# A change to a kernel

A Trainium2 kernel in raw Bass. Each change is traced through the code before it is run; then its result is given, and at the end why.

## The inputs

The reference program's inputs, by name, type and shape:

~~~text
L0_attn_x: float32 [8, 512, 128]
L0_attn_W_write: float32 [128, 128]
L0_attn_W_gate: float32 [1, 128]
L0_attn_W_out: float32 [128, 128]
L0_attn_W_beta: float32 [1, 128]
L0_attn_W_alpha: float32 [1, 128]
L0_attn_dt_bias: float32 [1]
L0_attn_A_log: float32 [1]
L0_ffn_Wqkv: float32 [6, 128, 3072]
L0_ffn_q_scale: float32 [6, 64]
L0_ffn_k_scale: float32 [6, 64]
L0_ffn_Wo: float32 [6, 1024, 128]
L0_ffn_ln_g: float32 [6, 128]
L0_ffn_ln_b: float32 [6, 128]
L0_ffn_W1: float32 [6, 128, 682]
L0_ffn_b1: float32 [6, 682]
L0_ffn_W2: float32 [6, 341, 128]
L0_ffn_b2: float32 [6, 128]
L1_attn_wq: float32 [128, 1, 128]
L1_attn_wk: float32 [128, 1, 128]
L1_attn_wv: float32 [128, 1, 128]
L1_attn_wo: float32 [1, 128, 128]
L1_ffn_Wg: float32 [128, 8]
L1_ffn_bg: float32 [8]
L1_ffn_W1: float32 [8, 128, 512]
L1_ffn_b1: float32 [8, 512]
L1_ffn_W2: float32 [8, 512, 128]
L1_ffn_b2: float32 [8, 128]
L2_attn_Wqk: float32 [128, 128]
L2_attn_bqk: float32 [128]
L2_attn_Wv: float32 [128, 128]
L2_attn_bv: float32 [128]
L2_attn_gamma: float32 [2, 128]
L2_attn_beta: float32 [2, 128]
L2_attn_rel_emb: float32 [32, 1]
L2_ffn_router_w: float32 [128, 8]
L2_ffn_router_b: float32 [8]
L2_ffn_W1: float32 [8, 128, 512]
L2_ffn_b1: float32 [8, 512]
L2_ffn_W2: float32 [8, 512, 128]
L2_ffn_b2: float32 [8, 128]
L3_attn_Wq: float32 [128, 128]
L3_attn_bq: float32 [128]
L3_attn_Wk: float32 [128, 128]
L3_attn_bk: float32 [128]
L3_attn_Wv: float32 [128, 128]
L3_attn_bv: float32 [128]
L3_attn_Wo: float32 [128, 128]
L3_attn_bo: float32 [128]
L3_ffn_Wg: float32 [8, 128]
L3_ffn_W1: float32 [8, 128, 512]
L3_ffn_b1: float32 [8, 512]
L3_ffn_W2: float32 [8, 512, 128]
L3_ffn_b2: float32 [8, 128]
~~~

## The kernel

This version passes the check below. Parts that the changes do not touch are left out, as marked.

~~~python
import math
import numpy as np
import concourse.bass as bass
from concourse import mybir
from contextlib import ExitStack
F32 = mybir.dt.float32
F32R = mybir.dt.float32r
BF16 = mybir.dt.bfloat16
ALU = mybir.AluOpType
ACT = mybir.ActivationFunctionType
AX = mybir.AxisListType.X
P = 128
SEQS = 8
TOKENS = 512
TILES = TOKENS // P
LN_EPS = 1e-5
NEVER = -3.0e38
# ... lines 18 to 21 left out
    def sb(self, name, shape, dtype=F32):
        return self.ctx.enter_context(self.nc.sbuf_tensor(f"{self.name}_{name}", shape, dtype))
# ... lines 24 to 53 left out
            def tile(i, t):
                return g.X[:, bass.ds(pair * 2 + (i - 2), 1), t * P:(t + 1) * P]
# ... lines 56 to 103 left out
def moe_phase(nc, g, name, w, gelu, top2):
    E, FC = 8, 4
    def body(ph):
# ... lines 107 to 146 left out
        gelu_done = ph.sem("gelu_done")
        y_done = ph.sem("y_done")
        y_added = ph.sem("y_added")
# ... lines 150 to 315 left out
def softmax_attention_phase(nc, g, name, w, causal_only):
    rope = causal_only
    def body(ph):
# ... lines 319 to 340 left out
        probs_t = ph.sb("probs_t", [P, 2, TOKENS])
        neg_max = ph.sb("neg_max", [P, TILES])
        row_sum = ph.sb("row_sum", [P, TILES])
        inv_sum = ph.sb("inv_sum", [P, TILES])
# ... lines 345 to 355 left out
        def keys(t):
            return t + 1 if causal_only else TILES
        norm = Normaliser(nc, ph, g, score_ps)
        with nc.Block() as block:
# ... lines 360 to 403 left out
            def _(pe):
# ... lines 405 to 409 left out
                with pe.Fori(1, SEQS + 1) as s:
                    def scores(t):
# ... lines 412 to 424 left out
                    nc.tensor.matmul(turn_ps[:], wv[:], xs[:], start=True, stop=True).then_inc(q["v_projected"], 1)
# ... lines 426 to 506 left out
                        nc.vector.tensor_reduce(neg_max[:, t:t + 1], masked[:, t % 2, 0:n], AX, ALU.max, negate=True).then_inc(q["max_ready"], 1)
# ... lines 508 to 512 left out
def chunk_attention_phase(nc, g, name, w):
    PAIRS = SEQS // 2
    SPAN = 2 * P - 1
    def body(ph):
# ... lines 517 to 536 left out
        probs_t = ph.sb("probs_t", [P, 2, TOKENS])
        top = ph.sb("top", [P, 2, TILES])
# ... lines 539 to 552 left out
        with nc.Block() as block:
# ... lines 554 to 602 left out
                        nc.tensor.matmul(a_ps[i][:], wqk[:], xs[:, i], start=True, stop=True).then_inc(q["qk_projected"], 1)
# ... lines 604 to 629 left out
            def _(dve):
# ... lines 631 to 637 left out
                with dve.Fori(1, PAIRS + 1) as pair:
# ... lines 639 to 651 left out
                    for i in range(2):
# ... lines 653 to 656 left out
                        nc.vector.tensor_reduce(top[:, i], tiles(masked, i), AX, ALU.max).then_inc(q["max_ready"], 1)
                        dve.wait_ge(q["max_ready"], at(i))
                        nc.vector.tensor_tensor(tiles(masked, i), tiles(masked, i), spread(top, i), ALU.subtract).then_inc(q["centred"], 1)
                    for i in range(2):
                        dve.wait_ge(q["probs_ready"], at(i))
                        nc.vector.tensor_reduce(total[:, i], tiles(probs, i), AX, ALU.add).then_inc(q["sum_ready"], 1)
                        dve.wait_ge(q["sum_ready"], at(i))
                        nc.vector.reciprocal(inv[:, i], total[:, i]).then_inc(q["inv_ready"], 1)
                    for i in range(2):
                        dve.wait_ge(q["inv_ready"], at(i))
                        dve.wait_ge(q["out_done"], at(i) + 2)
                        for t in range(TILES):
                            xt = g.X[:, bass.ds(pair * 2 + (i - 2), 1), t * P:(t + 1) * P].rearrange("p a t -> p (a t)")
                            last = nc.vector.scalar_tensor_tensor(xt, o_ps[i][:, t * P:(t + 1) * P], inv[:, i, t:t + 1], xt, ALU.mult, ALU.add)
# ... lines 671 to 689 stand in the diff
        wqkv_hi, wqkv_lo = (sb(n, [P, 3 * INNER], F32R) for n in ("wqkv_hi", "wqkv_lo"))
        ys_hi, ys_lo = (sb(n, [P, 2, TOKENS], F32R) for n in ("ys_hi", "ys_lo"))
        wo = sb("wo", [P, CH, P])
# ... lines 693 to 695 left out
        ln = sb("ln", [P, 3])
        scales = sb("scales", [P, 2, LAYERS, HD])
# ... lines 698 to 704 stand in the diff
        sines = sb("sines", [P, 2 * INNER])
        normed = sb("normed", [P, 2 * INNER])
        norm2 = sb("norm2", [P, 2 * HEADS])
        norm2c = sb("norm2c", [P, 2 * HEADS])
# ... lines 709 to 720 stand in the diff
        stats = sb("stats", [P, TILES, 6])
        mean_var = sb("mean_var", [P, TILES, 2])
        var_eps = sb("var_eps", [P, TILES])
        rstd = sb("rstd", [P, TILES])
        y_hat = sb("y_hat", [P, TOKENS])
        xn = sb("xn", [P, TOKENS])
# ... lines 727 to 735 stand in the diff
                   "ys_hi_ready": 1, "y_tok_ready": 1, "xn_ready": 1, "gelu_done": 3,
                   "stats_ready": 1, "aggregated": 1, "var_ready": 1, "y_hat_ready": 1, "prod_ready": 3, "seq_done": 1,
                   "ys_ready": 1, "rstd_ready": 1}
        q = {k: ph.sem(k) for k in (*per_tile, *per_seq)}
        consts_loaded, wqkv_loaded, wo_loaded, ffn_loaded = (ph.sem(k) for k in ("consts_loaded", "wqkv_loaded", "wo_loaded", "ffn_loaded"))
        vals_loaded = [ph.sem(f"vals_loaded{i}") for i in range(2)]
        split_hi, split_lo = ph.sem("split_hi"), ph.sem("split_lo")
        masks_ready, tables_ready, pads_ready = ph.sem("masks_ready"), ph.sem("tables_ready"), ph.sem("pads_ready")
# ... lines 744 to 750 left out
        def credit(eng, made):
            for k in made:
                eng.sem_inc(q[k], per_tile[k] * TILES if k in per_tile else per_seq[k] * 2)
        def tile(key, m, k=None):
            c = per_tile[key]
            return (m + TILES) * c + (c if k is None else k)
# ... lines 757 to 771 stand in the diff
            return buf[:, a * INNER:(a + 1) * INNER].rearrange("p (h d) -> p h d", d=HD)
        norm = Normaliser(nc, ph, g, [bank[:, 0, :], bank[:, 1, :]], rot[:].rearrange("p (i t) -> p i t", i=4)[:, 0:2])
        with nc.Block() as block:
            @block.sync
            def _(sp):
                sp.dma_start(base[:], w["rotary"]).then_inc(consts_loaded, 16)
                sp.dma_start(band[:], w["band"]).then_inc(consts_loaded, 16)
                for i, key in enumerate(("q_scale", "k_scale")):
                    sp.dma_start(scales[:, i].rearrange("p l d -> p (l d)"), w[key].rearrange("l d -> (l d)").partition_broadcast(P)).then_inc(consts_loaded, 16)
# ... lines 781 to 783 left out
                def load_wo(layer):
                    sp.wait_ge(q["wo_done"], tile("wo_done", layer * PER_LAYER - 1))
                    sp.dma_start(wo[:], w["Wo"][layer].rearrange("(c p) d -> p c d", p=P)).then_inc(wo_loaded, 16)
                def load_ffn(layer):
                    sp.wait_ge(q["seq_done"], seq("seq_done", layer * SEQS - 1))
# ... lines 789 to 791 left out
                    for i, key in enumerate(("ln_g", "ln_b", "b2")):
                        sp.dma_start(ln[:, i:i + 1], w[key][layer].unsqueeze(1)).then_inc(ffn_loaded, 16)
                    for side in range(2):
# ... lines 795 to 797 left out
                        sp.dma_start(b1[0:HIDDEN - 2 * P, 3 * side + 2:3 * side + 3], w["b1"][layer, at + 2 * P:at + HIDDEN].unsqueeze(1)).then_inc(ffn_loaded, 16)
                    sp.nop().then_inc(ffn_loaded, 16)
                def window_values(m):
# ... lines 801 to 811 stand in the diff
                for k in range(-2, ALL + 8):
                    layer, at = k // PER_LAYER, k % PER_LAYER
                    if is_tile(k + 1):
# ... lines 815 to 822 left out
            def _(pe):
                norm.tensor(pe)
                credit(pe, PE_MADE)
                pe.wait_ge(pads_ready, 2)
# ... lines 827 to 830 left out
                def ys_of(m):
                    cols = slice(m % TILES * P, (m % TILES + 1) * P)
# ... lines 833 to 868 stand in the diff
                    last.then_inc(q["v_projected"], 1)
                def project_qk(m, a, k):
                    if m % TILES == 0 and a == 0:
# ... lines 872 to 928 stand in the diff
                    last.then_inc(q["wo_done"], 1)
# ... lines 930 to 936 stand in the diff
                        for odd in range(2):
                            rows = slice(HD * odd, HD * odd + HD)
# ... lines 939 to 945 stand in the diff
                    last.then_inc(q["ffn_back"], 1)
# ... lines 947 to 964 stand in the diff
                    last.then_inc(q["w2_done"], 1)
# ... lines 966 to 982 stand in the diff
                    if is_tile(k - 1):
                        turn_out(k - 1, k)
                    if is_tile(k):
# ... lines 986 to 989 left out
                        ffn_a(n - 2, k)
# ... lines 991 to 999 stand in the diff
            def _(act):
                norm.scalar(act)
                credit(act, ACT_MADE)
                def split_weights(layer, part):
                    cols = slice(part * INNER, (part + 1) * INNER)
                    act.wait_ge(wqkv_loaded, 16 * (layer + 1))
                    if part < 2:
                        act.wait_ge(q["qk_projected"], tile("qk_projected", layer * PER_LAYER - 1))
                    else:
                        act.wait_ge(q["v_projected"], tile("v_projected", layer * PER_LAYER - 1))
                    nc.scalar.copy(wqkv_hi[:, cols], stage[:, cols]).then_inc(split_hi, 1)
                def read_sequence(n):
                    s = n % SEQS
                    if n >= SEQS:
                        act.wait_ge(q["seq_done"], seq("seq_done", n - SEQS))
# ... lines 1015 to 1040 stand in the diff
                    c0 = BACK + m % TILES * P
                    dst = q_t[:] if a == 0 else k_t[:, :, c0:c0 + P]
                    nc.scalar.copy(dst, two(QK_TURN[a]).rearrange("p (c t) -> p c t", t=P)).then_inc(q["qkt_copied"], 1)
                def copy_out(m):
                    act.wait_ge(q["out_turned"], tile("out_turned", m))
                    act.wait_ge(q["wo_done"], tile("wo_done", m - 1))
                    nc.scalar.copy(att_t[:].rearrange("p c t -> p (c t)"), two(OUT_TURN)).then_inc(q["out_copied"], 1)
                def copy_turned(n):
                    act.wait_ge(q["ffn_turned"], seq("ffn_turned", n))
                    act.wait_ge(q["y_hat_ready"], seq("y_hat_ready", n - 1))
# ... lines 1051 to 1053 left out
                    last.then_inc(q["y_tok_ready"], 1)
                def scale_norm(n):
                    act.wait_ge(ffn_loaded, FFN_LOADS * (n // SEQS + 1))
                    act.wait_ge(q["ffn_back"], seq("ffn_back", n))
                    act.wait_ge(q["a_done"], seq("a_done", n - 1))
                    nc.scalar.activation(xn[:], bank[:, FFN_BACK, :], ACT.Identity, bias=ln[:, 1:2], scale=ln[:, 0:1]).then_inc(q["xn_ready"], 1)
                def gelus(n):
                    nc.scalar.activation(table_pick[:, 1:2], table_pick[:, 0:1], ACT.Gelu)
                    act.wait_ge(q["w2_done"], seq("w2_done", n - 1))
                    for i, (h0, hn) in enumerate(HCH):
                        act.wait_ge(q["gate_done"], seq("gate_done", n, i + 1))
                        nc.scalar.activation(gates[0:hn, i, :], bank[0:hn, FFN_HIDDEN[i], :], ACT.Gelu, bias=b1[0:hn, 3 + i:4 + i]).then_inc(q["gelu_done"], 1)
                    nc.scalar.activation(table_pick[:, 2:3], table_pick[:, 0:1], ACT.Exp)
                act.wait_ge(pads_ready, 2)
                for part in range(3):
                    split_weights(0, part)
                read_sequence(0)
# ... lines 1071 to 1089 stand in the diff
                    if is_tile(k - 1):
                        copy_out(k - 1)
# ... lines 1092 to 1102 left out
                    if is_tile(k + 2) and (k + 2) % PER_LAYER == 0 and k > 0:
                        split_weights((k + 2) // PER_LAYER, 2)
            @block.gpsimd
# ... lines 1106 to 1113 stand in the diff
                    pool.wait_ge(q["ys_hi_ready"], seq("ys_hi_ready", n))
                    nc.gpsimd.tensor_tensor(ys_lo[0:HD, n % 2, :], g.XHP[0:HD, s, 1:], ys_hi[0:HD, n % 2, :].bitcast(F32), ALU.subtract)
                    nc.gpsimd.tensor_tensor(ys_lo[HD:P, n % 2, :], g.XHP[HD:P, s, 0:TOKENS], ys_hi[HD:P, n % 2, :].bitcast(F32),
                                            ALU.subtract).then_inc(q["ys_ready"], 1)
                    pool.wait_ge(q["ys_ready"], seq("ys_ready", n))
                def rotate(m, a):
                    pool.wait_ge(q["products_ready"], tile("products_ready", m, a + 1))
# ... lines 1121 to 1126 left out
                    pool.wait_ge(q["norms_guarded"], tile("norms_guarded", m, a + 1))
# ... lines 1128 to 1147 left out
            def _(dve):
                norm.vector(dve)
                nc.vector.memset(table_pick[:], 0.0)
# ... lines 1151 to 1157 stand in the diff
                            return scales[:, a, layer:layer + 1, cols].to_broadcast([P, TILES, width])
                        nc.vector.tensor_tensor(table[:, :, 2 * a, :], base[:, :, 2 * a, :], scale_of(slice(0, 64), 64), ALU.mult)
                        nc.vector.tensor_tensor(table[:, :, 2 * a + 1, 32:64], base[:, :, 2 * a + 1, 0:32], scale_of(slice(32, 64), 32), ALU.mult)
                        last = nc.vector.tensor_tensor(table[:, :, 2 * a + 1, 0:32], base[:, :, 2 * a + 1, 32:64], scale_of(slice(0, 32), 32), ALU.mult)
                    last.then_inc(tables_ready, 1)
                def split_weights(layer, part):
# ... lines 1164 to 1178 stand in the diff
                    dve.wait_ge(q["qk_turned"], tile("qk_turned", m - 1, a + 1))
                    nc.vector.tensor_tensor(of_heads(normed, a), of_heads(rot, a), inv_norm[:, a * HEADS:(a + 1) * HEADS].unsqueeze(2).to_broadcast([P, HEADS, HD]),
                                            ALU.mult).then_inc(q["qk_normed"], 1)
                def products(m, a):
                    if m % PER_LAYER == 0 and a == 0:
                        dve.wait_ge(tables_ready, m // PER_LAYER + 1)
                    dve.wait_ge(q["squared"], tile("squared", m, a + 1))
                    dve.wait_ge(q["qk_normed"], tile("qk_normed", m - 1, a + 1))
                    src = two(QK[a]).rearrange("p (h d) -> p h d", d=HD)
                    for out, row in ((rot, 2 * a), (sines, 2 * a + 1)):
                        last = nc.vector.tensor_tensor(of_heads(out, a), src, table[:, m % TILES, row, :].unsqueeze(1).to_broadcast([P, HEADS, HD]), ALU.mult)
                    last.then_inc(q["products_ready"], 1)
                def sum_squares(m, a):
                    cols = slice(a * HEADS, (a + 1) * HEADS)
                    nc.vector.tensor_reduce(norm2[:, cols], of_heads(squares, a), AX, ALU.add).then_inc(q["norms_ready"], 1)
# ... lines 1194 to 1210 stand in the diff
                    dve.wait_ge(q["wo_done"], tile("wo_done", m))
                    y = g.XH[:, s, c0:c0 + P]
                    nc.vector.tensor_tensor(y, bank[:, WO_BANK, 0:P], y, ALU.add).then_inc(q["y_added"], 1)
                def ffn_stats(n):
                    dve.wait_ge(q["y_tok_ready"], seq("y_tok_ready", n))
# ... lines 1216 to 1218 left out
                    dve.wait_ge(q["stats_ready"], seq("stats_ready", n))
# ... lines 1220 to 1222 left out
                    dve.wait_ge(q["aggregated"], seq("aggregated", n))
# ... lines 1224 to 1231 left out
                def ffn_products(n):
                    for i, (h0, hn) in enumerate(HCH):
                        dve.wait_ge(q["gelu_done"], seq("gelu_done", n, i + 1))
                        dve.wait_ge(q["a_done"], seq("a_done", n, i + 1))
                        nc.vector.scalar_tensor_tensor(gates[0:hn, i, :], bank[0:hn, FFN_HIDDEN[i], :], b1[0:hn, i:i + 1], gates[0:hn, i, :],
                                                       ALU.add, ALU.mult).then_inc(q["prod_ready"], 1)
                def ffn_add(n):
                    s = n % SEQS
                    dve.wait_ge(q["w2_done"], seq("w2_done", n))
                    nc.vector.scalar_tensor_tensor(g.XH[:, s, :], bank[:, FFN_OUT, :], ln[:, 2:3], g.XH[:, s, :], ALU.add, ALU.add).then_inc(q["seq_done"], 1)
                scale_tables(0)
                for part in range(3):
                    split_weights(0, part)
# ... lines 1245 to 1252 stand in the diff
                    if is_tile(k + 2):
                        products(k + 2, 0)
# ... lines 1255 to 1309 left out
def delta_rule_phase(nc, g, name, w):
    PAIRS, CHUNK, LEVELS = SEQS // 2, 64, 6
    CHUNKS = TOKENS // CHUNK
    def body(ph):
# ... lines 1314 to 1337 left out
        bank = [[ph.ps(f"bank{i}{k}", [P, TOKENS]) for k in range(4)] for i in range(2)]
# ... lines 1339 to 1347 left out
        count.update(t1_done=LEVELS, t1_ready=LEVELS - 1, u_done=LEVELS - 2, ut_done=LEVELS - 1, inv_ready=LEVELS, inv_t_ready=LEVELS, off_ready=LEVELS,
                     vs_done=CHUNKS, update_done=CHUNKS, v_new_ready=CHUNKS, state_ready=CHUNKS + 1)
# ... lines 1350 to 1352 left out
        loaded, weights_turned, weights_ready, rate_ready, pads_ready, wait_taken = (
# ... lines 1354 to 1362 left out
        def wait(eng, pair, key, i, k=1):
# ... lines 1364 to 1381 left out
        with nc.Block() as block:
# ... lines 1383 to 1391 left out
            def _(pe):
# ... lines 1393 to 1399 left out
                with pe.Fori(1, PAIRS + 1) as pair:
# ... lines 1401 to 1470 left out
                    for c in range(CHUNKS):
                        t, rows, own = c // 2, slice(CHUNK * (c % 2), CHUNK * (c % 2) + CHUNK), slice(c * CHUNK, (c + 1) * CHUNK)
# ... lines 1473 to 1491 left out
            def _(act):
# ... lines 1493 to 1499 left out
                with act.Fori(1, PAIRS + 1) as pair:
                    def copy(i, k, dst, key, done_key):
                        wait(act, pair, done_key, i)
                        done(nc.scalar.copy(dst, bank[i][k][:]), key, i)
# ... lines 1504 to 1568 left out
            def _(dve):
# ... lines 1570 to 1574 left out
                with dve.Fori(1, PAIRS + 1) as pair:
# ... lines 1576 to 1595 left out
                        done(nc.vector.scalar_tensor_tensor(sm["sp"][:, i], sm["u"][:, i], 0.0, sm["ln_u"][:, i], ALU.max, ALU.add), "sp_ready", i)
# ... lines 1597 to 1637 left out
                    for c in range(CHUNKS):
                        t, rows = c // 2, slice(CHUNK * (c % 2), CHUNK * (c % 2) + CHUNK)
# ... lines 1640 to 1659 left out
        def sb(name, shape):
            return ctx.enter_context(nc.sbuf_tensor(name, shape, F32))
# ... lines 1662 to 1664 left out
        self.ident = sb("ident", [P, P])
# ... lines 1666 to 1717 left out
def shape_constants():
    f = np.float32
    c = {"ident": np.eye(P, dtype=f), "rank8": np.tile(np.arange(8, 0, -1, dtype=f), (P, 1))}
# ... lines 1721 to 1728 left out
    half = np.arange(0, 64, 2, dtype=f)
    angle = np.arange(TOKENS, dtype=f)[:, None] * (f(1) / f(10000) ** (half / f(64)))[None]
    scale = ((half + f(25.6)) / f(89.6))[None] ** ((np.arange(TOKENS, dtype=f) - f(256)) / f(16))[:, None]
    angle, scale = np.tile(angle, 2).astype(np.float64), np.tile(scale, 2)
# ... lines 1733 to 1741 stand in the diff
    c["rope_cos"] = (np.concatenate([cos, cos, np.ones((64, TOKENS))]) * root).astype(f)
    c["rope_sin"] = (np.concatenate([sin, sin]) * root).astype(f)
# ... lines 1744 to 1764 left out
~~~

## The check

Each version is built for the chip and then run in the instruction-level simulator with its race detector on. The run must end, and the outputs must be finite and agree with the reference within bounds. A version can fail by a data race, a semaphore race, a deadlock, NaN or inf, wrong values, a read of memory that it has not written, or a refusal by the build. The simulator fills memory that was never written with NaN and refuses most reads of bytes that still belong to an earlier tile.

## Change 1, to the kernel above

~~~diff
--- before.py
+++ after.py
@@ -671,19 +671,19 @@
                         last.then_inc(q["x_added"], 1)
     run_phase(nc, name, body)
 def local_transformer_phase(nc, g, name, w):
-    LAYERS, HEADS, HD, BLOCK, WIN, BACK = 6, 16, 64, 64, 96, 32
+    LAYERS, HEADS, HD, BLOCK, WIN, BACK = 6, 16, 64, 32, 64, 32
     INNER = HEADS * HD
     CH = INNER // P
     HIDDEN = 341
     HCH = [(0, P), (P, P), (2 * P, HIDDEN - 2 * P)]
-    PV_HEADS = [(0, 6), (6, 12), (12, 16)]
+    BLOCKS = P // BLOCK
     RUNS = LAYERS * SEQS
     ALL = RUNS * TILES
     PER_LAYER = SEQS * TILES
-    SCORES, PROBS, QK_TURN = ((0, 1), (2, 3)), ((0, 1), (2, 3)), ((0, 1), (2, 3))
-    QK, VALUES, OUT_TURN = ((6, 7), (4, 5)), (4, 5), (6, 7)
-    WEIGHED, WO_BANK = (0, 1, 2), 3
-    FFN_TURN, FFN_BACK, FFN_HIDDEN, FFN_OUT = (6, 7), 6, (6, 7, 5), 5
+    SCORES, VALUES, PROBS, OUT_TURN = (0, 1), (2, 3), (0, 1), (2, 3)
+    QK, QK_TURN = ((4, 5), (6, 7)), ((2, 3), (0, 1))
+    WEIGHED, WO_BANK = ((4, 5), (0, 1)), 2
+    FFN_TURN, FFN_BACK, FFN_HIDDEN, FFN_OUT = (6, 7), 6, (6, 7, 3), 3
     def body(ph):
         sb = ph.sb
         stage = sb("stage", [P, 3 * INNER])
@@ -698,7 +698,7 @@
         base = sb("base", [P, TILES, 4, HD])
         table = sb("table", [P, TILES, 4, HD])
         band = sb("band", [P, 2, WIN])
-        band4 = sb("band4", [P, 2, 4, WIN], BF16)
+        band8 = sb("band8", [P, 2, CH, WIN], BF16)
         ident16 = sb("ident16", [P, P], BF16)
         squares = sb("squares", [P, 2 * INNER])
         rot = sb("rot", [P, 2 * INNER])
@@ -709,12 +709,12 @@
         inv_norm = sb("inv_norm", [P, 2 * HEADS])
         q_t = sb("q_t", [P, CH, P])
         k_t = sb("k_t", [P, CH, BACK + TOKENS])
-        scores = sb("scores", [P, HEADS, WIN])
-        top = sb("top", [P, HEADS])
-        probs_t = sb("probs_t", [WIN, HEADS, P])
-        v_tile = sb("v_tile", [P, HEADS, HD + 1])
-        vals = sb("vals", [WIN, 2, 2, HEADS, HD + 1])
-        inv_sum = sb("inv_sum", [P, HEADS])
+        scores = sb("scores", [P, CH, 2, WIN])
+        top = sb("top", [P, 2, CH])
+        probs_t = sb("probs_t", [P, CH, P])
+        v_tile = sb("v_tile", [P, 2, CH, HD + 1])
+        vals = sb("vals", [P, 2, BLOCKS, CH, HD + 1])
+        inv_sum = sb("inv_sum", [P, 2, 2, 4])
         att = sb("att", [P, INNER])
         att_t = sb("att_t", [P, CH, P])
         y_tok = sb("y_tok", [P, TOKENS])
@@ -727,9 +727,9 @@
         gates = sb("gates", [P, 3, TOKENS])
         table_pick = sb("table_pick", [P, 3])
         bank = ph.ps("bank", [P, 8, TOKENS])
-        per_tile = {"scores_done": 2, "v_projected": 1, "qk_projected": 2, "probs_turned": 2, "qk_turned": 2, "out_turned": 1, "pv_done": 3, "wo_done": 1,
-                    "exp_done": 2, "v_copied": 1, "squared": 2, "probs_t_ready": 2, "qkt_copied": 2, "out_copied": 1,
-                    "max_ready": 2, "centred": 2, "qk_normed": 2, "products_ready": 2, "norms_ready": 2, "norms_guarded": 2,
+        per_tile = {"scores_done": 1, "v_projected": 1, "qk_projected": 2, "probs_turned": 1, "qk_turned": 2, "out_turned": 1, "pv_done": 2, "wo_done": 1,
+                    "exp_done": 1, "v_copied": 1, "squared": 2, "probs_t_ready": 1, "qkt_copied": 2, "out_copied": 1,
+                    "max_ready": 1, "centred": 1, "qk_normed": 2, "products_ready": 2, "norms_ready": 2, "norms_guarded": 2,
                     "sums_inverted": 1, "att_ready": 1, "y_added": 1,
                     "rotated": 2, "inv_norms_ready": 2}
         per_seq = {"ffn_turned": 1, "ffn_back": 1, "gate_done": 3, "a_done": 3, "w2_done": 1,
@@ -757,15 +757,13 @@
         def seq(key, n, k=None):
             c = per_seq[key]
             return (n + 2) * c + (c if k is None else k)
-        def vals_at(m):
-            p = m % 2
-            return sum(32 + (16 if i % TILES else 0) for i in range(p, m + 1, 2))
+        def vals_at(m, seen):
+            own = sum(16 * 2 * BLOCKS for i in range(m % 2, m + 1, 2))
+            return own + sum(16 * 2 for i in range(1 - m % 2, seen + 1, 2) if (i + 1) % TILES)
         def is_tile(m):
             return 0 <= m < ALL
         def is_seq(n):
             return 0 <= n < RUNS
-        def place(h):
-            return 8 * (h // 8) + 4 * (h % 2) + (h % 8) // 2
         def two(banks):
             return bank[:, banks[0]:banks[1] + 1, :].rearrange("p a n -> p (a n)")
         def of_heads(buf, a):
@@ -801,11 +799,17 @@
                     p = m % 2
                     sp.wait_ge(q["v_copied"], tile("v_copied", m))
                     sp.wait_ge(q["pv_done"], tile("pv_done", m - 2))
-                    sp.dma_start(vals[BACK:WIN, p, 0], v_tile[0:BLOCK]).then_inc(vals_loaded[p], 16)
-                    sp.dma_start(vals[:, p, 1], v_tile[BACK:P]).then_inc(vals_loaded[p], 16)
+                    for odd in range(2):
+                        keys = HD * odd
+                        sp.dma_start(vals[keys + BACK:keys + WIN, p, 0], v_tile[0:BLOCK, odd]).then_inc(vals_loaded[p], 16)
+                        for b in range(1, BLOCKS):
+                            r0 = (b - 1) * BLOCK
+                            sp.dma_start(vals[keys:keys + WIN, p, b], v_tile[r0:r0 + WIN, odd]).then_inc(vals_loaded[p], 16)
                     if (m + 1) % TILES:
                         sp.wait_ge(q["pv_done"], tile("pv_done", m - 1))
-                        sp.dma_start(vals[0:BACK, 1 - p, 0], v_tile[P - BACK:P]).then_inc(vals_loaded[1 - p], 16)
+                        for odd in range(2):
+                            keys = HD * odd
+                            sp.dma_start(vals[keys:keys + BACK, 1 - p, 0], v_tile[P - BACK:P, odd]).then_inc(vals_loaded[1 - p], 16)
                 load_wqkv(0)
                 load_wo(0)
                 load_ffn(0)
@@ -833,36 +837,34 @@
                     return [y[:, m // TILES % 2, cols] for y in (ys_hi, ys_lo)]
                 def ffn_banks_read(k, banks):
                     n, t = k // TILES, k % TILES
-                    for key, m, parts in {0: [("prod_ready", n - 2, (6, 7, 5))], 1: [("y_tok_ready", n - 1, (6, 7)), ("seq_done", n - 2, (5,))],
-                                          2: [("xn_ready", n - 1, (6,))], 3: [("gelu_done", n - 1, (6, 7, 5))]}[t]:
+                    for key, m, parts in {0: [("prod_ready", n - 2, (6, 7, 3))], 1: [("y_tok_ready", n - 1, (6, 7)), ("seq_done", n - 2, (3,))],
+                                          2: [("xn_ready", n - 1, (6,))], 3: [("gelu_done", n - 1, (6, 7, 3))]}[t]:
                         if is_seq(m) and set(parts) & set(banks):
                             pe.wait_ge(q[key], seq(key, m))
-                def make_scores(m, half):
-                    if half == 0:
-                        pe.wait_ge(q["qkt_copied"], tile("qkt_copied", m))
-                        pe.wait_ge(q["att_ready"], tile("att_ready", m - 1))
-                    else:
-                        pe.wait_ge(q["y_added"], tile("y_added", m - 2))
+                def make_scores(m):
+                    pe.wait_ge(q["qkt_copied"], tile("qkt_copied", m))
+                    pe.wait_ge(q["att_ready"], tile("att_ready", m - 1))
                     t = m % TILES
                     for odd in range(2):
-                        nc.tensor.matmul(bank[:, SCORES[half][odd], 0:4 * WIN], ident16[:], band4[:, min(t, 1)].rearrange("p h k -> p (h k)"),
+                        nc.tensor.matmul(bank[:, SCORES[odd], :], ident16[:], band8[:, min(t, 1)].rearrange("p h k -> p (h k)"),
                                          start=True, stop=False, skip_group_check=True)
-                    for j in range(4):
-                        for odd in range(2):
-                            rows, c = slice(HD * odd, HD * odd + HD), 4 * half + j
-                            for b in range(2):
+                    for c in range(CH):
+                        for b in range(BLOCKS):
+                            for odd in range(2):
+                                rows = slice(HD * odd, HD * odd + HD)
                                 c0 = t * P + b * BLOCK
-                                last = nc.tensor.matmul(bank[b * BLOCK:(b + 1) * BLOCK, SCORES[half][odd], j * WIN:(j + 1) * WIN],
+                                last = nc.tensor.matmul(bank[b * BLOCK:(b + 1) * BLOCK, SCORES[odd], c * WIN:(c + 1) * WIN],
                                                         q_t[rows, c, b * BLOCK:(b + 1) * BLOCK], k_t[rows, c, c0:c0 + WIN],
-                                                        start=False, stop=True, skip_group_check=True)
+                                                        start=False, stop=True, skip_group_check=True, tile_position=(HD * odd, b * BLOCK))
                     last.then_inc(q["scores_done"], 1)
                 def project_v(m, k):
                     if m % TILES == 0:
                         pe.wait_ge(q["ys_ready"], seq("ys_ready", m // TILES))
                     if m % PER_LAYER == 0:
                         pe.wait_ge(split_lo, 3 * (m // PER_LAYER) + 3)
-                    pe.wait_ge(q["products_ready"], tile("products_ready", m))
-                    ffn_banks_read(k - 1, (5,))
+                    pe.wait_ge(q["y_added"], tile("y_added", k - 2))
+                    pe.wait_ge(q["qkt_copied"], tile("qkt_copied", m - 1, 1))
+                    ffn_banks_read(k - 1, (3,))
                     hi, lo = ys_of(m)
                     for i in range(2):
                         last = product(bank[:, VALUES[i], :], hi, lo, 2 * INNER + i * 512, 2 * INNER + (i + 1) * 512)
@@ -872,57 +874,59 @@
                         pe.wait_ge(q["ys_ready"], seq("ys_ready", m // TILES))
                     if m % PER_LAYER == 0:
                         pe.wait_ge(split_lo, 3 * (m // PER_LAYER) + 1 + a)
+                    pe.wait_ge(q["products_ready"], tile("products_ready", m - 1, a + 1))
                     if a == 0:
-                        pe.wait_ge(q["out_copied"], tile("out_copied", k - 2))
+                        pe.wait_ge(q["att_ready"], tile("att_ready", k - 1))
+                    else:
                         ffn_banks_read(k - 1, (6, 7))
-                    else:
-                        pe.wait_ge(q["v_copied"], tile("v_copied", m - 1))
                     hi, lo = ys_of(m)
                     for i in range(2):
                         c0 = a * INNER + i * 512
                         last = product(bank[:, QK[a][i], :], hi, lo, c0, c0 + 512)
                     last.then_inc(q["qk_projected"], 1)
-                def turn_probs(m, half):
-                    pe.wait_ge(q["exp_done"], tile("exp_done", m, half + 1))
-                    for j in range(8):
-                        last = nc.tensor.transpose(bank[0:WIN, PROBS[half][j // 4], j % 4 * P:(j % 4 + 1) * P], scores[:, 8 * half + j, :], g.ident[:])
+                def turn_probs(m):
+                    pe.wait_ge(q["exp_done"], tile("exp_done", m))
+                    for c in range(CH):
+                        last = nc.tensor.transpose(bank[:, PROBS[c // 4], c % 4 * P:(c % 4 + 1) * P], scores[:, c].rearrange("p a k -> p (a k)"), g.ident[:])
                     last.then_inc(q["probs_turned"], 1)
                 def turn_qk(m, a):
                     pe.wait_ge(q["qk_normed"], tile("qk_normed", m, a + 1))
-                    pe.wait_ge(q["probs_t_ready"], tile("probs_t_ready", m - 1, a + 1))
+                    if a == 0:
+                        pe.wait_ge(q["v_copied"], tile("v_copied", m))
+                    else:
+                        pe.wait_ge(q["probs_t_ready"], tile("probs_t_ready", m - 1))
                     for j in range(8):
                         last = nc.tensor.transpose(bank[:, QK_TURN[a][j // 4], j % 4 * P:(j % 4 + 1) * P], normed[:, (8 * a + j) * P:(8 * a + j + 1) * P], g.ident[:])
                     last.then_inc(q["qk_turned"], 1)
                 def turn_out(m, k):
                     pe.wait_ge(q["att_ready"], tile("att_ready", m))
-                    if is_tile(k + 2):
-                        pe.wait_ge(q["products_ready"], tile("products_ready", k + 2, 1))
+                    if is_tile(k + 1):
+                        pe.wait_ge(q["qkt_copied"], tile("qkt_copied", k + 1, 1))
                     else:
-                        pe.wait_ge(q["out_copied"], tile("out_copied", m - 1))
-                        ffn_banks_read(k - 1, (6, 7))
+                        pe.wait_ge(q["y_added"], tile("y_added", m - 1))
+                        ffn_banks_read(k - 1, (3,))
                     for j in range(CH):
                         last = nc.tensor.transpose(bank[:, OUT_TURN[j // 4], j % 4 * P:(j % 4 + 1) * P], att[:, j * P:(j + 1) * P], g.ident[:])
                     last.then_inc(q["out_turned"], 1)
                 def weigh_values(m):
-                    pe.wait_ge(vals_loaded[m % 2], vals_at(m))
-                    for i, (h0, h1) in enumerate(PV_HEADS):
-                        pe.wait_ge(q["probs_t_ready"], tile("probs_t_ready", m, 1 if h1 <= 8 else 2))
-                        if is_tile(m + 1):
-                            pe.wait_ge(q["qkt_copied"], tile("qkt_copied", m + 1, 1 if i < 2 else 2))
-                        for h in range(h0, h1):
-                            for b in range(2):
-                                last = nc.tensor.matmul(bank[b * BLOCK:(b + 1) * BLOCK, WEIGHED[i], (h - h0) * (HD + 1):(h - h0 + 1) * (HD + 1)],
-                                                        probs_t[:, place(h), b * BLOCK:(b + 1) * BLOCK], vals[:, m % 2, b, h, :], start=True, stop=True)
+                    pe.wait_ge(vals_loaded[m % 2], vals_at(m, m - 1))
+                    pe.wait_ge(q["probs_t_ready"], tile("probs_t_ready", m))
+                    for i in range(2):
+                        if i == 0 and is_tile(m + 2):
+                            pe.wait_ge(q["products_ready"], tile("products_ready", m + 2, 1))
+                        if i == 1 and is_tile(m + 1):
+                            pe.wait_ge(q["qkt_copied"], tile("qkt_copied", m + 1))
+                        for j in range(4):
+                            for b in range(BLOCKS):
+                                for odd in range(2):
+                                    rows, c = slice(HD * odd, HD * odd + HD), 4 * i + j
+                                    last = nc.tensor.matmul(bank[b * BLOCK:(b + 1) * BLOCK, WEIGHED[i][odd], j * (HD + 1):(j + 1) * (HD + 1)],
+                                                            probs_t[rows, c, b * BLOCK:(b + 1) * BLOCK], vals[rows, m % 2, b, c, :], start=True, stop=True,
+                                                            tile_position=(HD * odd, b * BLOCK))
                         last.then_inc(q["pv_done"], 1)
                 def project_out(m):
                     if m % PER_LAYER == 0:
                         pe.wait_ge(wo_loaded, 16 * (m // PER_LAYER + 1))
-                    if is_tile(m + 2):
-                        pe.wait_ge(q["qkt_copied"], tile("qkt_copied", m + 2))
-                    elif is_tile(m + 1):
-                        pe.wait_ge(q["probs_t_ready"], tile("probs_t_ready", m + 1))
-                    else:
-                        pe.wait_ge(q["y_added"], tile("y_added", m - 1))
                     pe.wait_ge(q["out_copied"], tile("out_copied", m))
                     for c in range(CH):
                         last = nc.tensor.matmul(bank[:, WO_BANK, 0:P], wo[:, c, :], att_t[:, c, :], start=(c == 0), stop=(c == CH - 1))
@@ -930,7 +934,8 @@
                 def after_qk(k):
                     if is_tile(k + 2):
                         pe.wait_ge(q["products_ready"], tile("products_ready", k + 2))
-                def ffn_turn(n):
+                def ffn_turn(n, k):
+                    after_qk(k)
                     pe.wait_ge(q["y_added"], tile("y_added", n * TILES + 3))
                     s = n % SEQS
                     for t in range(TILES):
@@ -939,7 +944,8 @@
                             c0 = t * P + 1 - odd
                             last = nc.tensor.transpose(bank[:, FFN_TURN[odd], t * HD:(t + 1) * HD], g.XHP[rows, s, c0:c0 + P], g.ident[rows, rows])
                     last.then_inc(q["ffn_turned"], 1)
-                def ffn_back(n):
+                def ffn_back(n, k):
+                    after_qk(k)
                     pe.wait_ge(q["y_hat_ready"], seq("y_hat_ready", n))
                     for t in range(TILES):
                         last = nc.tensor.transpose(bank[:, FFN_BACK, t * P:(t + 1) * P], y_hat[:, t * P:(t + 1) * P], g.ident[:])
@@ -947,18 +953,16 @@
                 def ffn_gate(n, k):
                     pe.wait_ge(q["xn_ready"], seq("xn_ready", n))
                     pe.wait_ge(ffn_loaded, FFN_LOADS * (n // SEQS + 1))
+                    after_qk(k)
+                    pe.wait_ge(q["seq_done"], seq("seq_done", n - 1))
                     for i, (h0, hn) in enumerate(HCH):
-                        if i == 2:
-                            after_qk(k)
                         nc.tensor.matmul(bank[0:hn, FFN_HIDDEN[i], :], w1[:, HIDDEN + h0:HIDDEN + h0 + hn], xn[:], start=True, stop=True).then_inc(q["gate_done"], 1)
                 def ffn_a(n, k):
+                    after_qk(k)
                     for i, (h0, hn) in enumerate(HCH):
                         pe.wait_ge(q["gelu_done"], seq("gelu_done", n, i + 1))
-                        if i == 2:
-                            after_qk(k)
                         nc.tensor.matmul(bank[0:hn, FFN_HIDDEN[i], :], w1[:, h0:h0 + hn], xn[:], start=True, stop=True).then_inc(q["a_done"], 1)
                 def ffn_out(n, k):
-                    after_qk(k)
                     pe.wait_ge(q["prod_ready"], seq("prod_ready", n))
                     for i, (h0, hn) in enumerate(HCH):
                         last = nc.tensor.matmul(bank[:, FFN_OUT, :], w2[0:hn, i, :], gates[0:hn, i, :], start=(i == 0), stop=(i == 2))
@@ -966,17 +970,14 @@
                 for k in range(-2, ALL + 8):
                     n, t = k // TILES, k % TILES
                     if is_tile(k):
-                        make_scores(k, 0)
-                        make_scores(k, 1)
+                        make_scores(k)
                     if is_tile(k + 1):
                         project_v(k + 1, k)
                     if is_tile(k + 2):
                         project_qk(k + 2, 0, k)
+                        project_qk(k + 2, 1, k)
                     if is_tile(k):
-                        turn_probs(k, 0)
-                        turn_probs(k, 1)
-                    if is_tile(k + 2):
-                        project_qk(k + 2, 1, k)
+                        turn_probs(k)
                     if is_tile(k + 1):
                         turn_qk(k + 1, 0)
                         turn_qk(k + 1, 1)
@@ -991,9 +992,9 @@
                     if t == 1 and is_seq(n - 2):
                         ffn_out(n - 2, k)
                     if t == 1 and is_seq(n - 1):
-                        ffn_turn(n - 1)
+                        ffn_turn(n - 1, k)
                     if t == 2 and is_seq(n - 1):
-                        ffn_back(n - 1)
+                        ffn_back(n - 1, k)
                     if t == 3 and is_seq(n - 1):
                         ffn_gate(n - 1, k)
             @block.scalar
@@ -1015,26 +1016,23 @@
                     act.wait_ge(q["v_projected"], tile("v_projected", (n - 1) * TILES - 1))
                     nc.scalar.copy(ys_hi[0:HD, n % 2, :], g.XHP[0:HD, s, 1:])
                     nc.scalar.copy(ys_hi[HD:P, n % 2, :], g.XHP[HD:P, s, 0:TOKENS]).then_inc(q["ys_hi_ready"], 1)
-                def exponentials(m, half):
-                    act.wait_ge(q["centred"], tile("centred", m, half + 1))
-                    nc.scalar.activation(scores[:, 8 * half:8 * half + 8, :], scores[:, 8 * half:8 * half + 8, :], ACT.Exp).then_inc(q["exp_done"], 1)
+                def exponentials(m):
+                    act.wait_ge(q["centred"], tile("centred", m))
+                    nc.scalar.activation(scores[:], scores[:], ACT.Exp).then_inc(q["exp_done"], 1)
                 def copy_v(m):
                     act.wait_ge(q["v_projected"], tile("v_projected", m))
-                    for p in range(2):
-                        seen = [i for i in range(m) if (i + 1) % TILES or i % 2 == p]
-                        if seen:
-                            act.wait_ge(vals_loaded[p], vals_back(p, m - 1))
-                    nc.scalar.copy(v_tile[:, :, 0:HD], two(VALUES).rearrange("p (h d) -> p h d", d=HD)).then_inc(q["v_copied"], 1)
-                def vals_back(p, m):
-                    return sum((32 if i % 2 == p else 0) + (16 if i % 2 != p and (i + 1) % TILES else 0) for i in range(m + 1))
+                    if m >= 1:
+                        act.wait_ge(vals_loaded[(m - 1) % 2], vals_at(m - 1, m - 2))
+                        act.wait_ge(vals_loaded[m % 2], vals_at(m - 2, m - 1))
+                    nc.scalar.copy(v_tile[:, :, :, 0:HD], two(VALUES).rearrange("p (c a d) -> p a c d", a=2, d=HD)).then_inc(q["v_copied"], 1)
                 def square(m, a):
                     act.wait_ge(q["qk_projected"], tile("qk_projected", m, a + 1))
                     act.wait_ge(q["norms_ready"], tile("norms_ready", m - 1, a + 1))
                     nc.scalar.activation(squares[:, a * INNER:(a + 1) * INNER], two(QK[a]), ACT.Square).then_inc(q["squared"], 1)
-                def copy_probs(m, half):
-                    act.wait_ge(q["probs_turned"], tile("probs_turned", m, half + 1))
+                def copy_probs(m):
+                    act.wait_ge(q["probs_turned"], tile("probs_turned", m))
                     act.wait_ge(q["pv_done"], tile("pv_done", m - 1))
-                    nc.scalar.copy(probs_t[:, 8 * half:8 * half + 8, :].rearrange("p h t -> p (h t)"), two(PROBS[half])[0:WIN]).then_inc(q["probs_t_ready"], 1)
+                    nc.scalar.copy(probs_t[:].rearrange("p c t -> p (c t)"), two(PROBS)).then_inc(q["probs_t_ready"], 1)
                 def copy_qk(m, a):
                     act.wait_ge(q["qk_turned"], tile("qk_turned", m, a + 1))
                     act.wait_ge(q["scores_done"], tile("scores_done", m - 1))
@@ -1071,19 +1069,15 @@
                 read_sequence(1)
                 for k in range(-2, ALL + 8):
                     n, t = k // TILES, k % TILES
-                    if is_tile(k):
-                        exponentials(k, 0)
                     if is_tile(k + 1):
                         copy_v(k + 1)
                     if is_tile(k):
-                        exponentials(k, 1)
+                        exponentials(k)
                     if is_tile(k + 2):
                         square(k + 2, 0)
+                        square(k + 2, 1)
                     if is_tile(k):
-                        copy_probs(k, 0)
-                        copy_probs(k, 1)
-                    if is_tile(k + 2):
-                        square(k + 2, 1)
+                        copy_probs(k)
                     if is_tile(k + 1):
                         copy_qk(k + 1, 0)
                         copy_qk(k + 1, 1)
@@ -1106,8 +1100,8 @@
             def _(pool):
                 norm.gpsimd(pool)
                 nc.gpsimd.memset(k_t[:, :, 0:BACK], 0.0)
-                nc.gpsimd.memset(v_tile[:, :, HD:HD + 1], 1.0)
-                nc.gpsimd.memset(vals[0:BACK, :, 0].rearrange("p a h d -> p a (h d)"), 0.0).then_inc(pads_ready, 1)
+                nc.gpsimd.memset(v_tile[:].rearrange("p a c d -> p (a c) d")[:, :, HD:HD + 1], 1.0)
+                nc.gpsimd.memset(vals[:, :, 0].rearrange("p a h d -> p a (h d)"), 0.0).then_inc(pads_ready, 1)
                 credit(pool, POOL_MADE)
                 def read_sequence(n):
                     s = n % SEQS
@@ -1151,7 +1145,7 @@
                 credit(dve, DVE_MADE)
                 dve.wait_ge(consts_loaded, CONST_LOADS)
                 nc.vector.tensor_copy(ident16[:], g.ident[:])
-                nc.vector.tensor_copy(band4[:], band[:].unsqueeze(2).to_broadcast([P, 2, 4, WIN])).then_inc(pads_ready, 1)
+                nc.vector.tensor_copy(band8[:], band[:].unsqueeze(2).to_broadcast([P, 2, CH, WIN])).then_inc(pads_ready, 1)
                 def scale_tables(layer):
                     for a in range(2):
                         def scale_of(cols, width):
@@ -1164,15 +1158,14 @@
                     cols = slice(part * INNER, (part + 1) * INNER)
                     dve.wait_ge(split_hi, 3 * layer + part + 1)
                     nc.vector.tensor_tensor(wqkv_lo[:, cols], stage[:, cols], wqkv_hi[:, cols].bitcast(F32), ALU.subtract).then_inc(split_lo, 1)
-                def centre(m, half):
-                    rows = scores[:, 8 * half:8 * half + 8, :].rearrange("p (a h) k -> p a h k", a=2)
-                    peak = top[:, 8 * half:8 * half + 8].rearrange("p (a h) -> p a h", a=2)
-                    src = bank[:, SCORES[half][0]:SCORES[half][1] + 1, 0:4 * WIN].rearrange("p a (h k) -> p a h k", k=WIN)
-                    dve.wait_ge(q["scores_done"], tile("scores_done", m, half + 1))
-                    nc.vector.tensor_reduce(peak, src, AX, ALU.max).then_inc(q["max_ready"], 1)
-                    dve.wait_ge(q["max_ready"], tile("max_ready", m, half + 1))
-                    dve.wait_ge(q["probs_turned"], tile("probs_turned", m - 1, half + 1))
-                    nc.vector.tensor_tensor(rows, src, peak.unsqueeze(3).to_broadcast([P, 2, 4, WIN]), ALU.subtract).then_inc(q["centred"], 1)
+                def centre(m):
+                    src = bank[:, SCORES[0]:SCORES[1] + 1, :].rearrange("p a (c k) -> p a c k", k=WIN)
+                    dve.wait_ge(q["scores_done"], tile("scores_done", m))
+                    nc.vector.tensor_reduce(top[:], src, AX, ALU.max).then_inc(q["max_ready"], 1)
+                    dve.wait_ge(q["max_ready"], tile("max_ready", m))
+                    dve.wait_ge(q["probs_turned"], tile("probs_turned", m - 1))
+                    nc.vector.tensor_tensor(scores[:].rearrange("p c a k -> p a c k"), src, top[:].unsqueeze(3).to_broadcast([P, 2, CH, WIN]),
+                                            ALU.subtract).then_inc(q["centred"], 1)
                 def normalise(m, a):
                     dve.wait_ge(q["rotated"], tile("rotated", m, a + 1))
                     dve.wait_ge(q["inv_norms_ready"], tile("inv_norms_ready", m, a + 1))
@@ -1194,17 +1187,17 @@
                     dve.wait_ge(q["norms_ready"], tile("norms_ready", m, a + 1))
                     nc.vector.tensor_scalar(norm2c[:, cols], norm2[:, cols], 1e-24, None, ALU.max).then_inc(q["norms_guarded"], 1)
                 def divide(m):
-                    for i, (h0, h1) in enumerate(PV_HEADS):
+                    def weighed(i):
+                        return bank[:, WEIGHED[i][0]:WEIGHED[i][1] + 1, 0:4 * (HD + 1)].rearrange("p a (c d) -> p a c d", d=HD + 1)
+                    for i in range(2):
                         dve.wait_ge(q["pv_done"], tile("pv_done", m, i + 1))
-                        src = bank[:, WEIGHED[i], 0:(h1 - h0) * (HD + 1)].rearrange("p (h d) -> p h d", d=HD + 1)
-                        last = nc.vector.reciprocal(inv_sum[:, h0:h1].unsqueeze(2), src[:, :, HD:HD + 1])
+                        last = nc.vector.reciprocal(inv_sum[:, i].unsqueeze(3), weighed(i)[:, :, :, HD:HD + 1])
                     last.then_inc(q["sums_inverted"], 1)
                     dve.wait_ge(q["sums_inverted"], tile("sums_inverted", m))
                     dve.wait_ge(q["out_turned"], tile("out_turned", m - 1))
-                    for i, (h0, h1) in enumerate(PV_HEADS):
-                        src = bank[:, WEIGHED[i], 0:(h1 - h0) * (HD + 1)].rearrange("p (h d) -> p h d", d=HD + 1)
-                        last = nc.vector.tensor_tensor(att[:, h0 * HD:h1 * HD].rearrange("p (h d) -> p h d", d=HD), src[:, :, 0:HD],
-                                                       inv_sum[:, h0:h1].unsqueeze(2).to_broadcast([P, h1 - h0, HD]), ALU.mult)
+                    for i in range(2):
+                        last = nc.vector.tensor_tensor(att[:, i * 512:(i + 1) * 512].rearrange("p (c a d) -> p a c d", a=2, d=HD), weighed(i)[:, :, :, 0:HD],
+                                                       inv_sum[:, i].unsqueeze(3).to_broadcast([P, 2, 4, HD]), ALU.mult)
                     last.then_inc(q["att_ready"], 1)
                 def add_output(m):
                     s, c0 = m // TILES % SEQS, m % TILES * P
@@ -1245,8 +1238,7 @@
                 for k in range(-2, ALL + 8):
                     n, t = k // TILES, k % TILES
                     if is_tile(k):
-                        centre(k, 0)
-                        centre(k, 1)
+                        centre(k)
                     if is_tile(k + 1):
                         normalise(k + 1, 0)
                         normalise(k + 1, 1)
@@ -1733,9 +1725,9 @@
     cos, sin = np.cos(angle), np.sin(angle) * np.where(np.arange(64) < 32, -1, 1)
     rotary = np.stack([cos * scale * 8, sin * scale * 8, cos / scale, sin / scale], 1).astype(f)
     c["rotary"] = rotary.reshape(TILES, P, 4, 64).transpose(1, 0, 2, 3)
-    r, k = np.arange(P)[:, None], np.arange(96)[None]
-    near = (k >= r % 64) & (k <= r % 64 + 32)
-    c["band"] = np.stack([np.where(near & ((r >= 64) | (k >= 32)), 0, NEVER), np.where(near, 0, NEVER)], 1).astype(f)
+    r, k = np.arange(P)[:, None], np.arange(64)[None]
+    near = (k >= r % 32) & (k <= r % 32 + 32)
+    c["band"] = np.stack([np.where(near & ((r >= 32) | (k >= 32)), 0, NEVER), np.where(near, 0, NEVER)], 1).astype(f)
     angle = np.arange(TOKENS, dtype=f)[:, None] * (f(10000) ** (-(np.arange(32) / 32)).astype(f))[None]
     cos, sin = np.cos(angle.astype(np.float64)).T, np.sin(angle.astype(np.float64)).T
     root = P ** -0.5
~~~

### Trace

1. Hunks in order.
 - Constants: BLOCK 64→32, WIN 96→64, BLOCKS=4. New bank plan: SCORES/PROBS/QK_TURN[1]/WEIGHED[1] on 0,1. VALUES/OUT_TURN/QK_TURN[0] on 2,3, WO_BANK 2. QK[0]/WEIGHED[0] on 4,5, QK[1] on 6,7. FFN on 6,7,3.
 - Buffers: band8, scores, top, probs_t, v_tile, vals, inv_sum reshaped.
 - per_tile counts: scores_done, probs_turned, exp_done, probs_t_ready, max_ready, centred 2→1; pv_done 3→2.
 - vals_at rewritten with `seen`; `place` dropped. window_values: eight own DMAs and two carry DMAs.
 - PE: all bank waits rewritten, tile_position added, both project_qk before turn_probs, after_qk in each FFN step except ffn_out.
 - ACT: whole-tile exponentials and copy_probs, copy_v first, square 1 earlier.
 - Pool: memsets reshaped. DVE: band8, centre, divide. Host: band is 64 wide.

2. Space. Old vals was 2·2·16·65·4 = 16640 B; new is 2·4·8·65·4 = 16640 B. scores goes 6144→4096, probs_t 8192→4096, band 1536→2048 for the bf16 copy. The total falls. PSUM is unchanged, and a score bank holds 8·64 = 512 fp32, exactly one bank.

3. Does the mask still match the window? Block b reads `k_t[rows, c, c0:c0 + WIN]`, c0 = tP+32b, with BACK=32 pad, so key = 32b−32+k and query = 32b+r%32. `k >= r % 32` and `k <= r % 32 + 32` gives keys q−32..q, as before (64-blocks gave the same). At t=0, rows below 32 need k≥32. Last column at t=3, b=3 is 384+96+64 = 544 = BACK+TOKENS, in bounds.

4. Layout. Head 2c+odd sits in rows 64·odd of chunk c. scores is [c, odd, k]; transposing `scores[:, c]` gives rows (odd,k), matching vals rows `keys = HD * odd`. copy_v rearranges `"p (c a d) -> p a c d"`; divide writes att columns `(c a d)` per 512, c = 4i+j. inv_sum[:, i] is [P,2,4], unsqueezed to [P,2,4,1], equal to the weighed slice. Access patterns keep three free dims. Each VectorE instruction has one PSUM tensor input.

5. Vals contents. Block b≥1 takes v_tile rows 32(b−1)..+64, at most 128; block 0 takes rows 0:32 at window rows 32:64, and its first 32 come from the previous tile's rows 96:128. Is block 0 of tile 0 unwritten? `nc.gpsimd.memset(vals[:, :, 0]...)` zeroes all partitions for both parities before pads_ready; ACT waits `pads_ready, 2` before any v_copied, and the DMA waits v_copied. Later sequence starts see finite stale rows times probability 0.

6. vals_loaded counts. Own: 2·(1+3)·16 = 128 = 16·2·BLOCKS. Carry: 32. m=0: weigh waits vals_at(0,−1)=128. m=1: own 128 plus carry of 0, 160. m=4: own 0,2,4 = 384, carry i=1 only (3 excluded) = 416. Could a later DMA fill a partial count? The next increments on that semaphore are the carry of m+1, which waits `pv_done` of m, or, where m+1 has no carry, the own DMAs of m+2, which wait `pv_done` of m too. So the threshold is the full total and nothing more can be in flight. The Trainium skill's DMA page warns about two DMAs sharing one semaphore; here every earlier one is in the sum.

7. copy_v(m) must follow all reads of v_tile by tile m−1. Own: vals_at(m−1,m−2). Carry: vals_at(m−2,m−1); for m=1 that is 0+32. Later increments on both semaphores need v_copied of m. Closed, with no alternate increments.

8. Tiled matmuls. K=64 at rows 0/64, M=32 at column 32b, output partitions 32b, so position matches both operands. Odd selects a row tile and also a bank (`SCORES[odd]`, `WEIGHED[i][odd]`). The PSUM page says different row tiles into one bank × quadrant collide; here they never share a bank within these loops. The full-height band matmul precedes both, in another tiling mode (128 rows, not 64); the page's measured collision is between row tiles of one tiling mode. Its start=True clears each whole bank; the small ones add on disjoint columns per quadrant. In weigh_values each product is a one-matmul group, so clearing bits loses nothing.

9. Banks 0,1 over iteration k. make_scores(k) waits qkt_copied(k) (both halves) and att_ready(k−1), covering QK_TURN[1] and WEIGHED[1]. turn_probs waits exp_done, which follows both DVE reads of the scores. turn_qk(k+1,1) waits probs_t_ready(k). weigh i=1 waits qkt_copied(k+1), or at k=ALL−1 rests on probs_t_ready(k). All readers covered.

10. Banks 2,3. project_v(k+1) waits y_added(k−2), which implies wo_done and hence out_copied(k−2); qkt_copied(k,1); and FFN bank 3. turn_qk(k+1,0) waits v_copied(k+1). turn_out(k−1) waits qkt_copied(k+1,1). At k=ALL−1 it takes the other branch: y_added(ALL−3) plus FFN; the last QK_TURN[0] was already awaited at k=ALL−2. project_out lost several waits: its old y_added is supplied by project_v or that branch, and out_copied(m) remains. First trip k=−1: y_added(−3) needs 2 against credit 4.

11. Banks 4–7. project_qk(k+2,0) waits products_ready(k+1,1) (products itself follows squared) and att_ready(k−1) for WEIGHED[0]. Half 1 waits products_ready(k+1,2) and FFN reads of 6,7. weigh i=0 waits products_ready(k+2,1). k=−2: products_ready(−1,1) needs 7 against credit 8.

12. FFN. ffn_banks_read for k−1 with t=0..3 names prod_ready, y_tok_ready/seq_done, xn_ready, gelu_done, each matching what ran there. Did ffn_out lose after_qk harmfully? Bank 3 is not a QK bank. Does bank 3 still hold OUT_TURN? The call sites of weigh_values and project_out are in left-out lines; the printed out_copied wait in project_out guards this if it comes before the FFN calls. ffn_gate's new seq_done(n−1) covers FFN_OUT in bank 3, and a_done overwrites only after gelu_done.

13. Deadlock, iteration k. PE: scores(k), v(k+1), qk(k+2), turn_probs(k), turn_qk(k+1). ACT: copy_v(k+1), exp(k), squares(k+2), copy_probs(k), copy_qk(k+1). The orders agree. project_qk uses products(k+1) from the previous trip. copy_v(k+1) needs DMAs of tile k, which need pv_done(k−1), also previous. DVE: centre(k), normalise(k+1), products(k+2,0), none needing weigh(k). The remaining DVE order is left out; the old ffn_out at t=1 already required both products halves before ffn_turn.

14. WAR elsewhere. centre waits probs_turned(m−1) before rewriting scores; copy_probs waits pv_done(m−1) with the new count 2; divide waits out_turned(m−1); copy_qk waits scores_done(m−1). credit and tile both read per_tile, so changed counts stay consistent.

15. Weighing. No fault follows from the printed lines. The riskiest access is the reuse of bank 3 by FFN_HIDDEN/FFN_OUT among VALUES, OUT_TURN and QK_TURN; `ffn_banks_read(k - 1, (3,))` closes it on one side and `pe.wait_ge(q["out_copied"], tile("out_copied", m))` on the other. Residual doubt lies in the left-out loop order and acceptance of 64×32 tile positions. The forecast is a pass.

Verdict before the run: it passes the check (chance of passing: 83 in 100).

### Result

The version passed the check.

## Why change 1 passed

A near version failed with a data race:

~~~text
PsumBankConflict: PSUM bank conflict (core 0): PE WRITE(local_bank) and the earlier Activation READ(local_bank) both use PSUM bank 3, partitions 0-31, and nothing orders them: the earlier instruction is Activation instruction #289 and engine PE is only synchronized with Activation instructions through #285.
Prior Instruction I-45905 : ACT Activation wait:S[local_gate_done]>=9 out=[dt.float32@local_gates_set+1024:[[1536, 85], [1, 512]]] in=[dt.float32@local_bank_set+1536:[[4096, 85], [1, 512]], dt.float32@local_b1_set+5:[[6, 85], [1, 1]], 1, 0] func=ActivationFunctionType.Gelu  update:S[local_gelu_done]++1
[cut]
~~~

From that version to this one:

~~~diff
--- before.py
+++ after.py
@@ -838,6 +838,6 @@
                 def ffn_banks_read(k, banks):
                     n, t = k // TILES, k % TILES
-                    for key, m, parts in {0: [("prod_ready", n - 2, (6, 7, 5))], 1: [("y_tok_ready", n - 1, (6, 7)), ("seq_done", n - 2, (5,))],
-                                          2: [("xn_ready", n - 1, (6,))], 3: [("gelu_done", n - 1, (6, 7, 5))]}[t]:
+                    for key, m, parts in {0: [("prod_ready", n - 2, (6, 7, 3))], 1: [("y_tok_ready", n - 1, (6, 7)), ("seq_done", n - 2, (3,))],
+                                          2: [("xn_ready", n - 1, (6,))], 3: [("gelu_done", n - 1, (6, 7, 3))]}[t]:
                         if is_seq(m) and set(parts) & set(banks):
                             pe.wait_ge(q[key], seq(key, m))
~~~

The new plan moves the FFN's third hidden bank and its output to bank 3 (`FFN_HIDDEN, FFN_OUT = (6, 7, 3), 3`), which `VALUES` = (2, 3) now also uses. The place most easily broken is `project_v`, one trip after the gelus. Its guard `ffn_banks_read(k - 1, (3,))` works only if the table inside that helper also names bank 3, because a wait is issued only where `set(parts) & set(banks)` is non-empty.

The near version kept `(6, 7, 5)` and `(5,)` in that table, so the query `(3,)` met nothing and no wait was made. Its message shows the result. The Activation reads `local_bank_set+1536`, which is bank 3, over 85 partitions with `b1` column 5: chunk 2 of `gelus`, at `S[local_gate_done]>=9`, so n=0 and k=7. The PE write is not named; it is likely `project_v` at k=8. There, `ffn_banks_read(7, (3,))` selects t=3, whose entry `("gelu_done", n - 1, (6, 7, 3))` now gives the wait.

In the kernel before the change, table and query both said 5, so the same helper protected bank 5. The rule that two engines may not touch one bank and quadrant unordered comes from the message and from the Trainium skill's PSUM page.

The trace in hindsight. The forecast was right. Steps 10 and 12 decided it: step 10 counted the bank 3 wait in `project_v`, and step 12 matched the four keys of the table to the FFN work of the trip before. Step 15 named that reuse as the riskiest access. Step 12 compared keys only and did not mention that the tuples must hold 3, which is all the near version lacks. Steps 12 and 13 rested on left-out loop order, as did step 15, which also doubted the 64×32 tile positions. The pass settles both for the build and the simulator; a run on a chip is not run.

To carry over. When a change moves a PSUM role to another bank and a helper issues waits by intersecting bank lists, check that the helper's own table and the list of every caller that writes that bank both carry the new number, since a mismatch silently drops the wait.
